# A change to a kernel

A Trainium2 kernel in Tile for eight cores. Each change is traced through the code before it is run; then its result is given, and at the end why.

## The reference

~~~python
import numpy as np
import jax
import jax.numpy as jnp
def _softmax(x, axis=-1):
    return jax.nn.softmax(x, axis=axis)
def _gelu(x):
    return jax.nn.gelu(x, approximate=True)
def _silu(x):
    return jax.nn.silu(x)
def _sigmoid(x):
    return jax.nn.sigmoid(x)
def _layernorm(x, axis=-1, eps=1e-05):
    m = jnp.mean(x, axis=axis, keepdims=True)
    v = jnp.var(x, axis=axis, keepdims=True)
    return (x - m) / jnp.sqrt(v + eps)
def _scatter_add(tgt, idx, src, axis=0):
    return tgt.at[idx].add(src)
def _segment_sum(src, seg, n):
    return jax.ops.segment_sum(src, seg, n)
kernel_name = 'mk_adj_ffn_d1_adj_r2_41131b'
def setup_float32(seed: int=0):
    np.random.seed(seed)
    _w = jnp.asarray
    def _rec_inputs():
        import jax
        import jax.numpy as jnp
        _gk = jax.random.key(0)
        x = -0.0005963 + 1.001 * jax.random.normal(jax.random.fold_in(_gk, 1), (1354, 256), jnp.float32)
        _w = (1.0 + jnp.arange(1354, dtype=jnp.float32)) ** (-0.5)
        _w = _w / _w.mean()
        _pij = jnp.clip(0.00295421 * _w[:, None] * _w[None, :], 0.0, 1.0)
        _a = jax.random.uniform(jax.random.fold_in(_gk, 2), (1354, 1354)) < _pij
        _af = _a.astype(jnp.float32)
        adj = _af
        return (x, adj)
    x, adj = _rec_inputs()
    def _L0_gnn_setup():
        import jax, jax.numpy as jnp
        import numpy as np
        N = 3072
        D_IN = 256
        D_OUT = 256
        DENSITY = 0.005
        key = jax.random.key(0)
        ks = jax.random.split(key, 12)
        x = jax.random.normal(ks[0], (N, D_IN), dtype=jnp.float32)
        adj_a = (jax.random.uniform(ks[1], (N, N)) < DENSITY).astype(jnp.float32)
        adj_b = (jax.random.uniform(ks[2], (N, N)) < DENSITY).astype(jnp.float32)
        W_sa = jax.random.normal(ks[3], (D_IN, D_OUT), dtype=jnp.float32) * (1.414 / np.sqrt(D_IN + D_OUT))
        a_sa = jax.random.normal(ks[4], (1, 2 * D_OUT), dtype=jnp.float32) * (1.414 / np.sqrt(1 + 2 * D_OUT))
        stdv = 1.0 / np.sqrt(D_OUT)
        W_gcnb = jax.random.uniform(ks[5], (D_IN, D_OUT), minval=-stdv, maxval=stdv, dtype=jnp.float32)
        b_gcnb = jax.random.uniform(ks[6], (D_OUT,), minval=-stdv, maxval=stdv, dtype=jnp.float32)
        s = 1.0 / np.sqrt(2 * D_IN)
        Wa = jax.random.uniform(ks[7], (1, 2 * D_IN), minval=-s, maxval=s, dtype=jnp.float32)
        ba = jax.random.uniform(ks[8], (1,), minval=-s, maxval=s, dtype=jnp.float32)
        Wb = jax.random.uniform(ks[9], (1, 2 * D_IN), minval=-s, maxval=s, dtype=jnp.float32)
        bb = jax.random.uniform(ks[10], (1,), minval=-s, maxval=s, dtype=jnp.float32)
        return {'x': x, 'adj_a': adj_a, 'adj_b': adj_b, 'W_sa': W_sa, 'a_sa': a_sa, 'W_gcnb': W_gcnb, 'b_gcnb': b_gcnb, 'Wa': Wa, 'ba': ba, 'Wb': Wb, 'bb': bb}
    _L0_gnn_all = _L0_gnn_setup()
    _L0_gnn_in = {k: v for k, v in _L0_gnn_all.items() if k in ('W_sa', 'a_sa', 'W_gcnb', 'b_gcnb', 'Wa', 'ba', 'Wb', 'bb')}
    del _L0_gnn_all
    def _L0_ffn_setup():
        import jax, jax.numpy as jnp
        import numpy as np
        E = 16
        K = 4
        NEG = jnp.float32(-1e+20)
        def _swiglu(x, w1, w2, w3):
            a = x @ w1
            return a * jax.nn.sigmoid(a) * (x @ w2) @ w3
        key = jax.random.key(0)
        ks = jax.random.split(key, 9)
        B, S, D, H = (32, 256, 256, 1365)
        s = 0.02
        return {'x': jax.random.normal(ks[0], (B, S, D), jnp.float32), 'gate_w': jax.random.normal(ks[1], (D, E), jnp.float32) * s, 'routing_bias': jnp.zeros((E,), jnp.float32), 'w1': jax.random.normal(ks[2], (E, D, H), jnp.float32) * s, 'w2': jax.random.normal(ks[3], (E, D, H), jnp.float32) * s, 'w3': jax.random.normal(ks[4], (E, H, D), jnp.float32) * s, 'sw1': jax.random.normal(ks[5], (D, H), jnp.float32) * s, 'sw2': jax.random.normal(ks[6], (D, H), jnp.float32) * s, 'sw3': jax.random.normal(ks[7], (H, D), jnp.float32) * s}
    _L0_ffn_all = _L0_ffn_setup()
    _L0_ffn_in = {k: v for k, v in _L0_ffn_all.items() if k in ('gate_w', 'routing_bias', 'w1', 'w2', 'w3', 'sw1', 'sw2', 'sw3')}
    del _L0_ffn_all
    return {'x': x, 'adj': adj, 'L0_gnn_W_sa': _L0_gnn_in['W_sa'], 'L0_gnn_a_sa': _L0_gnn_in['a_sa'], 'L0_gnn_W_gcnb': _L0_gnn_in['W_gcnb'], 'L0_gnn_b_gcnb': _L0_gnn_in['b_gcnb'], 'L0_gnn_Wa': _L0_gnn_in['Wa'], 'L0_gnn_ba': _L0_gnn_in['ba'], 'L0_gnn_Wb': _L0_gnn_in['Wb'], 'L0_gnn_bb': _L0_gnn_in['bb'], 'L0_ffn_gate_w': _L0_ffn_in['gate_w'], 'L0_ffn_routing_bias': _L0_ffn_in['routing_bias'], 'L0_ffn_w1': _L0_ffn_in['w1'], 'L0_ffn_w2': _L0_ffn_in['w2'], 'L0_ffn_w3': _L0_ffn_in['w3'], 'L0_ffn_sw1': _L0_ffn_in['sw1'], 'L0_ffn_sw2': _L0_ffn_in['sw2'], 'L0_ffn_sw3': _L0_ffn_in['sw3']}
def reference_float32(x, adj, L0_gnn_W_sa, L0_gnn_a_sa, L0_gnn_W_gcnb, L0_gnn_b_gcnb, L0_gnn_Wa, L0_gnn_ba, L0_gnn_Wb, L0_gnn_bb, L0_ffn_gate_w, L0_ffn_routing_bias, L0_ffn_w1, L0_ffn_w2, L0_ffn_w3, L0_ffn_sw1, L0_ffn_sw2, L0_ffn_sw3):
    import jax
    import jax.numpy as jnp
    def _L0_gnn_ref(x, adj_a, adj_b, W_sa, a_sa, W_gcnb, b_gcnb, Wa, ba, Wb, bb):
        import jax, jax.numpy as jnp
        import numpy as np
        N = 3072
        D_IN = 256
        D_OUT = 256
        DENSITY = 0.005
        type_sum_a = adj_a @ x
        type_sum_b = adj_b @ x
        attn_a = jax.nn.sigmoid(jnp.concatenate([type_sum_a, x], axis=1) @ Wa.T + ba)
        attn_b = jax.nn.sigmoid(jnp.concatenate([type_sum_b, x], axis=1) @ Wb.T + bb)
        h = x @ W_sa
        Hd = h.shape[1]
        s_left = h @ a_sa[0, :Hd]
        s_right = h @ a_sa[0, Hd:]
        scores = s_left[:, None] + s_right[None, :]
        e = jnp.where(adj_a != 0, jnp.exp(-jax.nn.leaky_relu(scores, 0.01)), 0.0)
        attn = e / (jnp.sum(e, axis=1, keepdims=True) + 1e-05)
        x_a = attn @ h
        x_b = adj_b @ (x @ W_gcnb) + b_gcnb
        return jax.nn.sigmoid(attn_a * x_a + attn_b * x_b)
    def _L0_ffn_ref(x, gate_w, routing_bias, w1, w2, w3, sw1, sw2, sw3):
        import jax, jax.numpy as jnp
        import numpy as np
        E = 16
        K = 4
        NEG = jnp.float32(-1e+20)
        def _swiglu(x, w1, w2, w3):
            a = x @ w1
            return a * jax.nn.sigmoid(a) * (x @ w2) @ w3
        gate_out = x @ gate_w + routing_bias
        top_v, top_i = jax.lax.top_k(gate_out, K)
        chosen = jax.nn.one_hot(top_i, E, dtype=x.dtype).sum(axis=-2)
        masked = jnp.where(chosen > 0, gate_out, NEG)
        probs = jax.nn.softmax(masked, axis=-1)
        weights = probs * chosen
        out = _swiglu(x, sw1, sw2, sw3)
        for e in range(E):
            out = out + _swiglu(x, w1[e], w2[e], w3[e]) * weights[..., e:e + 1]
        return out
    x = x + _L0_gnn_ref(_layernorm(x, axis=-1), adj, adj, L0_gnn_W_sa, L0_gnn_a_sa, L0_gnn_W_gcnb, L0_gnn_b_gcnb, L0_gnn_Wa, L0_gnn_ba, L0_gnn_Wb, L0_gnn_bb)
    x = x + _L0_ffn_ref(_layernorm(x, axis=-1)[None], L0_ffn_gate_w, L0_ffn_routing_bias, L0_ffn_w1, L0_ffn_w2, L0_ffn_w3, L0_ffn_sw1, L0_ffn_sw2, L0_ffn_sw3)[0]
    return x
_drawn_inputs = setup_float32
def setup_float32(seed=0):
    import zlib
    import numpy as np
    out = dict(_drawn_inputs(seed))
    spreads = {'L0_ffn_routing_bias': (0.0, 0.8)}
    factors = {'L0_gnn_a_sa': 2.923,
     'L0_gnn_b_gcnb': 8.0,
     'L0_gnn_Wa': 2.737,
     'L0_ffn_gate_w': 3.772,
     'L0_ffn_w1': 3.268,
     'L0_ffn_w2': 3.222,
     'L0_ffn_w3': 3.225}
    for name, (base, spread) in spreads.items():
        noise = np.random.default_rng([zlib.crc32(name.encode()), seed]).standard_normal(out[name].shape)
        drawn = base * np.exp(spread * noise) if base else spread * noise
        out[name] = jnp.asarray(drawn.astype(out[name].dtype))
    for name, factor in factors.items():
        out[name] = (out[name] * factor).astype(out[name].dtype)
    return out
def setup_inputs():
    return {k: jnp.asarray(v).astype(jnp.bfloat16) for k, v in setup_float32(0).items()}
def reference(**inputs):
    out = reference_float32(**{k: v.astype(jnp.float32) for k, v in inputs.items()})
    return jax.tree.map(lambda v: v.astype(jnp.bfloat16), out)
~~~

## The kernel

This version passes the check below.

~~~python
import concourse.bass as bass
from concourse import mybir
from concourse.masks import make_identity
BF = mybir.dt.bfloat16
F32 = mybir.dt.float32
ALU = mybir.AluOpType
ACT = mybir.ActivationFunctionType
AX = mybir.AxisListType
N, D, H, E = 1354, 256, 1365, 16
NT, LAST = 11, 74
OWN, HALF = 170, 85
HT = [128] * 10 + [85]
def input_shard_spec():
    return {}
def kernel(tc, ins, outs):
    nc = tc.nc
    out = outs[0]
    x, adj = ins["x"], ins["adj"]
    pid = nc.partition_id()
    with tc.sbuf_pool(name="const", bufs=1) as cp, \
         tc.sbuf_pool(name="work", bufs=2) as wp, \
         tc.sbuf_pool(name="wts", bufs=2) as wt, \
         tc.psum_pool(name="ps", bufs=2) as pp:
        start = pid * 169 + pid // 7
        ident = cp.tile([128, 128], BF, name="ident")
        make_identity(nc, ident[:])
        ident32 = cp.tile([128, 128], F32, name="ident32")
        make_identity(nc, ident32[:])
        xo = cp.tile([HALF, 2, D], BF, name="xo")
        nc.sync.dma_start(out=xo[:], in_=x[bass.ds(start, OWN), :].rearrange("(h p) d -> p h d", p=HALF))
        xa = cp.tile([128, NT, D], BF, name="xa")
        nc.sync.dma_start(out=xa[:, 0:10, :], in_=x[0:1280, :].rearrange("(k p) d -> p k d", p=128))
        nc.sync.dma_start(out=xa[:LAST, 10, :], in_=x[1280:N, :])
        ao = cp.tile([HALF, 2, N], BF, name="ao")
        nc.scalar.dma_start(out=ao[:], in_=adj[bass.ds(start, OWN), :].rearrange("(h p) d -> p h d", p=HALF))
        wsa = cp.tile([128, 2, D], BF, name="wsa")
        nc.scalar.dma_start(out=wsa[:], in_=ins["L0_gnn_W_sa"].rearrange("(k p) d -> p k d", p=128))
        wgc = cp.tile([128, 2, D], BF, name="wgc")
        nc.scalar.dma_start(out=wgc[:], in_=ins["L0_gnn_W_gcnb"].rearrange("(k p) d -> p k d", p=128))
        asab = cp.tile([128, 2 * D], BF, name="asab")
        nc.scalar.dma_start(out=asab[:], in_=ins["L0_gnn_a_sa"][0:1, :].to_broadcast([128, 2 * D]))
        bgc = cp.tile([HALF, D], BF, name="bgc")
        nc.scalar.dma_start(out=bgc[:], in_=ins["L0_gnn_b_gcnb"].rearrange("(o d) -> o d", o=1).to_broadcast([HALF, D]))
        wab = cp.tile([128, 4, 2], BF, name="wab")
        with nc.allow_non_contiguous_dma(reason="small"):
            nc.gpsimd.dma_start(out=wab[:, :, 0], in_=ins["L0_gnn_Wa"].rearrange("o (k p) -> p (o k)", p=128))
            nc.gpsimd.dma_start(out=wab[:, :, 1], in_=ins["L0_gnn_Wb"].rearrange("o (k p) -> p (o k)", p=128))
        bab = cp.tile([HALF, 2], BF, name="bab")
        nc.gpsimd.dma_start(out=bab[:, 0:1], in_=ins["L0_gnn_ba"].rearrange("(o d) -> o d", o=1).to_broadcast([HALF, 1]))
        nc.gpsimd.dma_start(out=bab[:, 1:2], in_=ins["L0_gnn_bb"].rearrange("(o d) -> o d", o=1).to_broadcast([HALF, 1]))
        gw = cp.tile([128, 2, E], BF, name="gw")
        nc.gpsimd.dma_start(out=gw[:], in_=ins["L0_ffn_gate_w"].rearrange("(k p) e -> p k e", p=128))
        rb = cp.tile([HALF, E], BF, name="rb")
        nc.gpsimd.dma_start(out=rb[:], in_=ins["L0_ffn_routing_bias"].rearrange("(o d) -> o d", o=1).to_broadcast([HALF, E]))
        gw32 = cp.tile([128, 2, E], F32, name="gw32")
        nc.vector.tensor_copy(out=gw32[:], in_=gw[:])
        mhalf = cp.tile([128, 1], F32, name="mhalf")
        nc.vector.memset(mhalf[:], -0.5)
        ones = cp.tile([128, 1], BF, name="ones")
        nc.vector.memset(ones[:], 1.0)
        def layernorm(src, dst, rows, tag):
            st = wp.tile([128, 6], F32, tag="bnst")
            nc.vector.bn_stats(out=st[:rows], in_=src)
            mv = wp.tile([128, 2], F32, tag="bnmv")
            nc.vector.bn_aggr(out=mv[:rows], in_=st[:rows])
            rs = wp.tile([128, 1], F32, tag="bnrs")
            nc.vector.tensor_scalar(out=rs[:rows], in0=mv[:rows, 1:2], scalar1=1e-5, scalar2=None, op0=ALU.add)
            nc.gpsimd.tensor_tensor(out=rs[:rows], in0=rs[:rows], in1=mhalf[:rows], op=ALU.pow)
            nc.vector.tensor_scalar(out=dst, in0=src, scalar1=mv[:rows, 0:1], scalar2=rs[:rows], op0=ALU.subtract, op1=ALU.mult)
        xn = cp.tile([128, NT, D], BF, name="xn")
        xno = cp.tile([HALF, 2, D], BF, name="xno")
        for h in range(2):
            layernorm(xo[:, h, :], xno[:, h, :], HALF, "o")
        for k in range(NT):
            r = 128 if k < 10 else LAST
            layernorm(xa[:r, k, :], xn[:r, k, :], r, "a")
        v = cp.tile([128, 2, 2], F32, name="v")
        junk = cp.tile([128, D], F32, name="junk")
        for k in range(2):
            for s in range(2):
                nc.vector.tensor_tensor(out=junk[:], in0=wsa[:, k, :], in1=asab[:, s * D:(s + 1) * D], op=ALU.mult)
                nc.vector.reduce_sum(out=v[:, k, s:s + 1], in_=junk[:], axis=AX.X)
        vb = cp.tile([128, 2, 2], BF, name="vb")
        nc.vector.tensor_copy(out=vb[:], in_=v[:])
        xoT = cp.tile([128, 2, OWN], BF, name="xoT")
        for k in range(2):
            for h in range(2):
                pt = pp.tile([128, HALF], BF, tag="tr")
                nc.tensor.transpose(pt[:], xno[:, h, k * 128:(k + 1) * 128], ident[:HALF, :HALF])
                nc.scalar.copy(out=xoT[:, k, h * HALF:(h + 1) * HALF], in_=pt[:])
        vlb = cp.tile([128, 2, 128], BF, name="vlb")
        for k in range(2):
            nc.vector.tensor_copy(out=vlb[:, k, :], in_=v[:, k, 0:1].to_broadcast([128, 128]))
        psl = pp.tile([128, OWN], F32, tag="a")
        for k in range(2):
            nc.tensor.matmul(psl[:], lhsT=vlb[:, k, :], rhs=xoT[:, k, :], start=(k == 0), stop=(k == 1))
        slb = cp.tile([128, OWN], F32, name="slb")
        nc.vector.tensor_copy(out=slb[:], in_=psl[:])
        psr = pp.tile([128, NT], F32, tag="b")
        for k in range(NT):
            r = 128 if k < 10 else LAST
            xt = wp.tile([128, 2, 128], BF, tag="xt")
            for d in range(2):
                pt = pp.tile([128, 128], BF, tag="tr")
                nc.tensor.transpose(pt[:, :r], xn[:r, k, d * 128:(d + 1) * 128], ident[:r, :r])
                nc.scalar.copy(out=xt[:, d, :r], in_=pt[:, :r])
            for d in range(2):
                nc.tensor.matmul(psr[:r, k:k + 1], lhsT=xt[:, d, :r], rhs=vb[:, d, 1:2], start=(d == 0), stop=(d == 1))
        sr = cp.tile([128, NT], F32, name="sr")
        nc.vector.tensor_copy(out=sr[:, 0:10], in_=psr[:, 0:10])
        nc.vector.tensor_copy(out=sr[:LAST, 10:11], in_=psr[:LAST, 10:11])
        ea = cp.tile([128, NT, 2 * OWN], BF, name="ea")
        for k in range(NT):
            r = 128 if k < 10 else LAST
            for h in range(2):
                pt = pp.tile([128, HALF], BF, tag="tr")
                nc.tensor.transpose(pt[:r, :], ao[:, h, k * 128:k * 128 + r], ident[:HALF, :HALF])
                nc.scalar.copy(out=ea[:r, k, OWN + h * HALF:OWN + (h + 1) * HALF], in_=pt[:r, :])
            s = wp.tile([128, OWN], F32, tag="s")
            nc.vector.tensor_scalar(out=s[:r], in0=slb[:r], scalar1=sr[:r, k:k + 1], scalar2=None, op0=ALU.add)
            s2 = wp.tile([128, OWN], F32, tag="s2")
            nc.vector.scalar_tensor_tensor(out=s2[:r], in0=s[:r], scalar=0.01, in1=s[:r], op0=ALU.mult, op1=ALU.max)
            ex = wp.tile([128, OWN], BF, tag="ex")
            nc.scalar.activation(out=ex[:r], in_=s2[:r], func=ACT.Exp, scale=-1.0)
            nc.vector.scalar_tensor_tensor(out=ea[:r, k, 0:OWN], in0=ea[:r, k, OWN:2 * OWN], scalar=0.0, in1=ex[:r], op0=ALU.not_equal, op1=ALU.mult)
        eaT = cp.tile([128, 2, 2 * OWN], BF, name="eaT")
        for d in range(2):
            ps = pp.tile([128, 2 * OWN], F32, tag="a")
            for k in range(NT):
                r = 128 if k < 10 else LAST
                nc.tensor.matmul(ps[:], lhsT=xn[:r, k, d * 128:(d + 1) * 128], rhs=ea[:r, k, :], start=(k == 0), stop=(k == NT - 1))
            nc.scalar.copy(out=eaT[:, d, :], in_=ps[:])
        y = cp.tile([HALF, 2, D], F32, name="y")
        xn2 = cp.tile([HALF, 2, D], F32, name="xn2")
        w = cp.tile([HALF, 2, E], F32, name="w")
        xT = cp.tile([128, 2, OWN], BF, name="xT")
        xT32 = cp.tile([128, 2, OWN], F32, name="xT32")
        for h in range(2):
            hs = slice(h * HALF, (h + 1) * HALF)
            hs2 = slice(OWN + h * HALF, OWN + (h + 1) * HALF)
            pd = pp.tile([HALF, 4], F32, tag="b")
            for k in range(NT):
                r = 128 if k < 10 else LAST
                nc.tensor.matmul(pd[:, 0:1], lhsT=ea[:r, k, hs], rhs=ones[:r], start=(k == 0), stop=(k == NT - 1))
            pg = pp.tile([HALF, 4], F32, tag="b")
            for k in range(4):
                nc.tensor.matmul(pg[:, 0:2], lhsT=(eaT[:, k, hs2] if k < 2 else xoT[:, k - 2, hs]), rhs=wab[:, k, :], start=(k == 0), stop=(k == 3))
            pa = pp.tile([HALF, D], F32, tag="a")
            for k in range(2):
                nc.tensor.matmul(pa[:], lhsT=eaT[:, k, hs], rhs=wsa[:, k, :], start=(k == 0), stop=(k == 1))
            pb = pp.tile([HALF, D], F32, tag="a")
            for k in range(2):
                nc.tensor.matmul(pb[:], lhsT=eaT[:, k, hs2], rhs=wgc[:, k, :], start=(k == 0), stop=(k == 1))
            g = wp.tile([HALF, 2], F32, tag="g")
            nc.vector.tensor_tensor(out=g[:], in0=pg[:, 0:2], in1=bab[:], op=ALU.add)
            nc.scalar.activation(out=g[:], in_=g[:], func=ACT.Tanh, scale=0.5)
            nc.vector.tensor_scalar(out=g[:], in0=g[:], scalar1=0.5, scalar2=0.5, op0=ALU.mult, op1=ALU.add)
            den = wp.tile([HALF, 1], F32, tag="den")
            nc.vector.tensor_scalar(out=den[:], in0=pd[:, 0:1], scalar1=1e-5, scalar2=None, op0=ALU.add)
            nc.vector.reciprocal(out=den[:], in_=den[:])
            nc.vector.tensor_tensor(out=den[:], in0=den[:], in1=g[:, 0:1], op=ALU.mult)
            zb = wp.tile([HALF, D], F32, tag="zb")
            nc.vector.tensor_tensor(out=zb[:], in0=pb[:], in1=bgc[:], op=ALU.add)
            nc.vector.tensor_scalar(out=zb[:], in0=zb[:], scalar1=g[:, 1:2], scalar2=None, op0=ALU.mult)
            nc.vector.scalar_tensor_tensor(out=zb[:], in0=pa[:], scalar=den[:], in1=zb[:], op0=ALU.mult, op1=ALU.add)
            nc.scalar.activation(out=zb[:], in_=zb[:], func=ACT.Tanh, scale=0.5)
            nc.vector.tensor_scalar(out=zb[:], in0=zb[:], scalar1=0.5, scalar2=0.5, op0=ALU.mult, op1=ALU.add)
            nc.vector.tensor_tensor(out=y[:, h, :], in0=zb[:], in1=xo[:, h, :], op=ALU.add)
            layernorm(y[:, h, :], xn2[:, h, :], HALF, "o")
            for k in range(2):
                pt = pp.tile([128, HALF], F32, tag="tr")
                nc.tensor.transpose(pt[:], xn2[:, h, k * 128:(k + 1) * 128], ident32[:HALF, :HALF])
                nc.scalar.copy(out=xT32[:, k, hs], in_=pt[:])
                nc.vector.tensor_copy(out=xT[:, k, hs], in_=pt[:])
            pq = pp.tile([HALF, E], F32, tag="b")
            for k in range(2):
                nc.tensor.matmul(pq[:], lhsT=xT32[:, k, hs], rhs=gw32[:, k, :], start=(k == 0), stop=(k == 1))
            lg = wp.tile([HALF, E], F32, tag="lg")
            nc.vector.tensor_tensor(out=lg[:], in0=pq[:], in1=rb[:], op=ALU.add)
            m8 = wp.tile([HALF, 8], F32, tag="m8")
            nc.vector.max(out=m8[:], in_=lg[:])
            nm = wp.tile([HALF, 1], F32, tag="nm")
            nc.vector.tensor_scalar(out=nm[:], in0=m8[:, 0:1], scalar1=-1.0, scalar2=None, op0=ALU.mult)
            ex = wp.tile([HALF, E], F32, tag="exg")
            nc.scalar.activation(out=ex[:], in_=lg[:], func=ACT.Exp, bias=nm[:])
            nc.vector.scalar_tensor_tensor(out=ex[:], in0=lg[:], scalar=m8[:, 3:4], in1=ex[:], op0=ALU.is_ge, op1=ALU.mult)
            sm = wp.tile([HALF, 1], F32, tag="sm")
            nc.vector.reduce_sum(out=sm[:], in_=ex[:], axis=AX.X)
            nc.vector.reciprocal(out=sm[:], in_=sm[:])
            nc.vector.tensor_scalar(out=w[:, h, :], in0=ex[:], scalar1=sm[:], scalar2=None, op0=ALU.mult)
        for e in range(-1, E):
            if e < 0:
                s1, s2_, s3 = ins["L0_ffn_sw1"], ins["L0_ffn_sw2"], ins["L0_ffn_sw3"]
            else:
                s1, s2_, s3 = ins["L0_ffn_w1"][e], ins["L0_ffn_w2"][e], ins["L0_ffn_w3"][e]
            w1 = wt.tile([128, 2, H], BF, tag="w1")
            nc.sync.dma_start(out=w1[:], in_=s1.rearrange("(k p) h -> p k h", p=128))
            w2 = wt.tile([128, 2, H], BF, tag="w2")
            nc.sync.dma_start(out=w2[:], in_=s2_.rearrange("(k p) h -> p k h", p=128))
            w3 = wt.tile([128, 11, D], BF, tag="w3")
            nc.sync.dma_start(out=w3[:, 0:10, :], in_=s3[0:1280, :].rearrange("(k p) d -> p k d", p=128))
            nc.sync.dma_start(out=w3[:85, 10, :], in_=s3[1280:H, :])
            hT = wp.tile([128, 11, OWN], BF, tag="hT")
            for t in range(11):
                m = HT[t]
                pa = pp.tile([128, OWN], F32, tag="a")
                for k in range(2):
                    nc.tensor.matmul(pa[:m], lhsT=w1[:, k, t * 128:t * 128 + m], rhs=xT[:, k, :], start=(k == 0), stop=(k == 1))
                pb = pp.tile([128, OWN], F32, tag="b")
                for k in range(2):
                    nc.tensor.matmul(pb[:m], lhsT=w2[:, k, t * 128:t * 128 + m], rhs=xT[:, k, :], start=(k == 0), stop=(k == 1))
                sg = wp.tile([128, OWN], F32, tag="sg")
                nc.scalar.activation(out=sg[:m], in_=pa[:m], func=ACT.Silu)
                nc.vector.tensor_tensor(out=hT[:m, t, :], in0=sg[:m], in1=pb[:m], op=ALU.mult)
            for h in range(2):
                po = pp.tile([HALF, D], F32, tag="a")
                for t in range(11):
                    m = HT[t]
                    nc.tensor.matmul(po[:], lhsT=hT[:m, t, h * HALF:(h + 1) * HALF], rhs=w3[:m, t, :], start=(t == 0), stop=(t == 10))
                nc.vector.scalar_tensor_tensor(out=y[:, h, :], in0=po[:], scalar=(1.0 if e < 0 else w[:, h, e:e + 1]), in1=y[:, h, :], op0=ALU.mult, op1=ALU.add)
        mine = cp.tile([HALF, 2, D], BF, name="mine")
        nc.vector.tensor_copy(out=mine[:], in_=y[:])
        every = cp.tile([HALF, 8, 2, D], BF, name="every")
        with tc.collective(replica_groups=[list(range(8))], shared_outs=[every[:]], sems=1) as cc:
            (recv,) = cc.sems
            cc.remote_dma_broadcast_einops(every[:], mine[:], remote_sem=recv, repeat="R p h d -> S p R h d")
            cc.wait_inc(recv, 16, acquire=[every[:]])
        for h in range(2):
            rows = HALF - h
            nc.sync.dma_start(out=out[0:1183, :].rearrange("(r q) d -> q r d", q=169)[h * HALF:h * HALF + rows], in_=every[:rows, 0:7, h, :])
        nc.scalar.dma_start(out=out[1183:1184, :], in_=every[84:85, 6, 1, :])
        nc.scalar.dma_start(out=out[1184:N, :].rearrange("(h p) d -> p h d", p=HALF), in_=every[:, 7])
~~~

## The check

Each version is built for the chip and then run in the instruction-level simulator with its race detector on. The run must end, and the outputs must be finite and agree with the reference within bounds. A version can fail by a data race, a semaphore race, a deadlock, NaN or inf, wrong values, a read of memory that it has not written, or a refusal by the build. The simulator fills memory that was never written with NaN and refuses most reads of bytes that still belong to an earlier tile. Tile gives a tile its slot at its first write; tiles of one tag take their slots in the order in which the code first writes them, while other ready work may be reordered; a deadlock over slots is found when the kernel is built.

## Change 1, to the kernel above

~~~diff
--- before.py
+++ after.py
@@ -10,6 +10,11 @@
 NT, LAST = 11, 74
 OWN, HALF = 170, 85
 HT = [128] * 10 + [85]
+S, HS, NP, BIG, DUM = 216, 108, 5, 16384.0, 1360
+TAB = DUM + S
+FL = 340
+U32, I32 = mybir.dt.uint32, mybir.dt.int32
+ET = mybir.EngineType
 def input_shard_spec():
     return {}
 def kernel(tc, ins, outs):
@@ -19,7 +24,7 @@
     pid = nc.partition_id()
     with tc.sbuf_pool(name="const", bufs=1) as cp, \
          tc.sbuf_pool(name="work", bufs=2) as wp, \
-         tc.sbuf_pool(name="wts", bufs=2) as wt, \
+         tc.sbuf_pool(name="wts", bufs=1) as wt, \
          tc.psum_pool(name="ps", bufs=2) as pp:
         start = pid * 169 + pid // 7
         ident = cp.tile([128, 128], BF, name="ident")
@@ -58,6 +63,67 @@
         nc.vector.memset(mhalf[:], -0.5)
         ones = cp.tile([128, 1], BF, name="ones")
         nc.vector.memset(ones[:], 1.0)
+        W = []
+        for j in range(NP):
+            W.append((wt.tile([128, 2, H], BF, name=f"w1_{j}"), wt.tile([128, 2, H], BF, name=f"w2_{j}"), wt.tile([128, 11, D], BF, name=f"w3_{j}")))
+        W.append(W[0])
+        def load_expert(j, e):
+            w1, w2, w3 = W[j]
+            if e is None:
+                s1, s2_, s3 = ins["L0_ffn_sw1"], ins["L0_ffn_sw2"], ins["L0_ffn_sw3"]
+            else:
+                s1, s2_, s3 = (ins["L0_ffn_w%d" % i][bass.ds(e, 1)].rearrange("o a b -> (o a) b") for i in (1, 2, 3))
+            nc.sync.dma_start(out=w1[:], in_=s1.rearrange("(k p) h -> p k h", p=128))
+            nc.sync.dma_start(out=w2[:], in_=s2_.rearrange("(k p) h -> p k h", p=128))
+            nc.sync.dma_start(out=w3[:, 0:10, :], in_=s3[0:1280, :].rearrange("(k p) d -> p k d", p=128))
+            nc.sync.dma_start(out=w3[:85, 10, :], in_=s3[1280:H, :])
+        load_expert(0, None)
+        load_expert(1, pid * 2)
+        load_expert(2, pid * 2 + 1)
+        ohs = cp.tile([128, NP, E], F32, name="ohs")
+        offs = cp.tile([128, NP], F32, name="offs")
+        gio = cp.tile([128, 8, 3], F32, name="gio")
+        nc.gpsimd.iota(gio[:], pattern=[[1, 8], [8, 3]], base=0, channel_multiplier=0, allow_small_or_imprecise_dtypes=True)
+        g3 = cp.tile([128, 3], F32, name="g3")
+        nc.vector.tensor_copy(out=g3[:], in_=gio[:, bass.ds(pid, 1), :].rearrange("p o j -> p (o j)"))
+        eio = cp.tile([128, E], F32, name="eio")
+        nc.gpsimd.iota(eio[:], pattern=[[1, E]], base=0, channel_multiplier=0, allow_small_or_imprecise_dtypes=True)
+        eoh = cp.tile([128, 2, E], F32, name="eoh")
+        nc.gpsimd.iota(eoh[:], pattern=[[-1, 2], [1, E]], base=0, channel_multiplier=0, allow_small_or_imprecise_dtypes=True)
+        c2 = cp.tile([128, 1], F32, name="c2")
+        nc.vector.tensor_scalar(out=c2[:], in0=g3[:, 0:1], scalar1=2.0, scalar2=None, op0=ALU.mult)
+        nc.vector.tensor_scalar(out=ohs[:, 0:2, :], in0=eoh[:], scalar1=c2[:], scalar2=None, op0=ALU.is_equal)
+        nc.vector.memset(offs[:, 0:2], BIG)
+        iof = cp.tile([128, S], F32, name="iof")
+        nc.gpsimd.iota(iof[:], pattern=[[1, S]], base=0, channel_multiplier=0, allow_small_or_imprecise_dtypes=True)
+        iob = cp.tile([128, S], BF, name="iob")
+        nc.vector.tensor_copy(out=iob[:], in_=iof[:])
+        ndum = cp.tile([HS, 2], F32, name="ndum")
+        nc.gpsimd.iota(ndum[:], pattern=[[-HS, 2]], base=-DUM, channel_multiplier=-1, allow_small_or_imprecise_dtypes=True)
+        onesm = cp.tile([HALF, 128], BF, name="onesm")
+        nc.vector.memset(onesm[:], 1.0)
+        um = cp.tile([HALF, 128], BF, name="um")
+        nc.vector.memset(um[:], 1.0)
+        nc.gpsimd.affine_select(out=um[:], in_=um[:], pattern=[[1, 128]], compare_op=ALU.is_gt, fill=0.0, base=0, channel_multiplier=-1)
+        valid = cp.tile([HALF, 16], BF, name="valid")
+        nc.vector.memset(valid[:], 1.0)
+        vv = valid[:, 0:12].rearrange("p (r t) -> p r t", t=2)[:, :, 1]
+        nc.gpsimd.affine_select(out=vv, in_=vv, pattern=[[0, 6]], compare_op=ALU.is_gt, fill=0.0, base=HALF - 1, channel_multiplier=-1)
+        aux = cp.tile([HALF, 16, 19], BF, name="aux")
+        auf = cp.tile([HALF, 16, 2], F32, name="auf")
+        nc.gpsimd.iota(auf[:, :, 0], pattern=[[1, 16]], base=0, channel_multiplier=0, allow_small_or_imprecise_dtypes=True)
+        nc.gpsimd.iota(auf[:, :, 1], pattern=[[0, 16]], base=0, channel_multiplier=1, allow_small_or_imprecise_dtypes=True)
+        nc.vector.tensor_copy(out=aux[:, :, 16:18], in_=auf[:])
+        nc.vector.memset(aux[:, :, 18:19], 1.0)
+        M = cp.tile([HALF, 17, E], BF, name="M")
+        nc.vector.memset(M[:, 16, :], 0.0)
+        tab = nc.dram_tensor("tab", [TAB, D], BF)
+        acc = nc.dram_tensor("acc", [TAB, D], BF)
+        zero = cp.tile([HALF, 16, D], BF, name="zero")
+        nc.gpsimd.memset(zero[:], 0.0)
+        nc.scalar.dma_start(out=acc[0:DUM, :].rearrange("(s p) d -> p s d", p=HALF), in_=zero[:])
+        nc.scalar.dma_start(out=acc[DUM:TAB, :].rearrange("(p k) d -> p k d", k=3), in_=zero[:72, 0:3, :])
+        nc.scalar.dma_start(out=tab[DUM:TAB, :].rearrange("(p k) d -> p k d", k=3), in_=zero[:72, 0:3, :])
         def layernorm(src, dst, rows, tag):
             st = wp.tile([128, 6], F32, tag="bnst")
             nc.vector.bn_stats(out=st[:rows], in_=src)
@@ -188,45 +254,131 @@
             nc.vector.reduce_sum(out=sm[:], in_=ex[:], axis=AX.X)
             nc.vector.reciprocal(out=sm[:], in_=sm[:])
             nc.vector.tensor_scalar(out=w[:, h, :], in0=ex[:], scalar1=sm[:], scalar2=None, op0=ALU.mult)
-        for e in range(-1, E):
-            if e < 0:
-                s1, s2_, s3 = ins["L0_ffn_sw1"], ins["L0_ffn_sw2"], ins["L0_ffn_sw3"]
-            else:
-                s1, s2_, s3 = ins["L0_ffn_w1"][e], ins["L0_ffn_w2"][e], ins["L0_ffn_w3"][e]
-            w1 = wt.tile([128, 2, H], BF, tag="w1")
-            nc.sync.dma_start(out=w1[:], in_=s1.rearrange("(k p) h -> p k h", p=128))
-            w2 = wt.tile([128, 2, H], BF, tag="w2")
-            nc.sync.dma_start(out=w2[:], in_=s2_.rearrange("(k p) h -> p k h", p=128))
-            w3 = wt.tile([128, 11, D], BF, tag="w3")
-            nc.sync.dma_start(out=w3[:, 0:10, :], in_=s3[0:1280, :].rearrange("(k p) d -> p k d", p=128))
-            nc.sync.dma_start(out=w3[:85, 10, :], in_=s3[1280:H, :])
-            hT = wp.tile([128, 11, OWN], BF, tag="hT")
-            for t in range(11):
-                m = HT[t]
-                pa = pp.tile([128, OWN], F32, tag="a")
-                for k in range(2):
-                    nc.tensor.matmul(pa[:m], lhsT=w1[:, k, t * 128:t * 128 + m], rhs=xT[:, k, :], start=(k == 0), stop=(k == 1))
-                pb = pp.tile([128, OWN], F32, tag="b")
-                for k in range(2):
-                    nc.tensor.matmul(pb[:m], lhsT=w2[:, k, t * 128:t * 128 + m], rhs=xT[:, k, :], start=(k == 0), stop=(k == 1))
-                sg = wp.tile([128, OWN], F32, tag="sg")
-                nc.scalar.activation(out=sg[:m], in_=pa[:m], func=ACT.Silu)
-                nc.vector.tensor_tensor(out=hT[:m, t, :], in0=sg[:m], in1=pb[:m], op=ALU.mult)
-            for h in range(2):
-                po = pp.tile([HALF, D], F32, tag="a")
-                for t in range(11):
-                    m = HT[t]
-                    nc.tensor.matmul(po[:], lhsT=hT[:m, t, h * HALF:(h + 1) * HALF], rhs=w3[:m, t, :], start=(t == 0), stop=(t == 10))
-                nc.vector.scalar_tensor_tensor(out=y[:, h, :], in0=po[:], scalar=(1.0 if e < 0 else w[:, h, e:e + 1]), in1=y[:, h, :], op0=ALU.mult, op1=ALU.add)
-        mine = cp.tile([HALF, 2, D], BF, name="mine")
-        nc.vector.tensor_copy(out=mine[:], in_=y[:])
-        every = cp.tile([HALF, 8, 2, D], BF, name="every")
+        mine = cp.tile([HALF, 2, D + E], BF, name="mine")
+        nc.vector.tensor_copy(out=mine[:, :, 0:D], in_=xn2[:])
+        nc.vector.tensor_copy(out=mine[:, :, D:], in_=w[:])
+        every = cp.tile([HALF, 8, 2, D + E], BF, name="every")
         with tc.collective(replica_groups=[list(range(8))], shared_outs=[every[:]], sems=1) as cc:
             (recv,) = cc.sems
             cc.remote_dma_broadcast_einops(every[:], mine[:], remote_sem=recv, repeat="R p h d -> S p R h d")
             cc.wait_inc(recv, 16, acquire=[every[:]])
-        for h in range(2):
-            rows = HALF - h
-            nc.sync.dma_start(out=out[0:1183, :].rearrange("(r q) d -> q r d", q=169)[h * HALF:h * HALF + rows], in_=every[:rows, 0:7, h, :])
-        nc.scalar.dma_start(out=out[1183:1184, :], in_=every[84:85, 6, 1, :])
-        nc.scalar.dma_start(out=out[1184:N, :].rearrange("(h p) d -> p h d", p=HALF), in_=every[:, 7])
+        ev = every[:].rearrange("p r h d -> p (r h) d")
+        nc.scalar.dma_start(out=tab[0:DUM, :].rearrange("(s p) d -> p s d", p=HALF), in_=ev[:, :, 0:D])
+        def ffn(j, xt, n, halves, evac):
+            w1, w2, w3 = W[j]
+            hT = wp.tile([128, 11, S], BF, tag="hT")
+            for t in range(11):
+                m = HT[t]
+                pa = pp.tile([128, S], F32, tag="a")
+                for k in range(2):
+                    nc.tensor.matmul(pa[:m, :n], lhsT=w1[:, k, t * 128:t * 128 + m], rhs=xt[:, k, :], start=(k == 0), stop=(k == 1))
+                pb = pp.tile([128, S], F32, tag="b")
+                for k in range(2):
+                    nc.tensor.matmul(pb[:m, :n], lhsT=w2[:, k, t * 128:t * 128 + m], rhs=xt[:, k, :], start=(k == 0), stop=(k == 1))
+                sg = wp.tile([128, S], F32, tag="sg")
+                nc.scalar.activation(out=sg[:m, :n], in_=pa[:m, :n], func=ACT.Silu)
+                nc.vector.tensor_tensor(out=hT[:m, t, :n], in0=sg[:m, :n], in1=pb[:m, :n], op=ALU.mult)
+            r = n // halves
+            for h in range(halves):
+                po = pp.tile([128, D], F32, tag="o")
+                for t in range(11):
+                    m = HT[t]
+                    nc.tensor.matmul(po[:r], lhsT=hT[:m, t, h * r:(h + 1) * r], rhs=w3[:m, t, :], start=(t == 0), stop=(t == 10))
+                evac(h, po)
+        nc.vector.scalar_tensor_tensor(out=M[:, 0:16, :], in0=ev[:, :, D:], scalar=0.0, in1=valid[:].unsqueeze(2).to_broadcast([HALF, 16, E]), op0=ALU.is_gt, op1=ALU.mult)
+        prk = pp.tile([128, 17, E], F32, tag="o")
+        nc.tensor.matmul(prk[:].rearrange("p s e -> p (s e)"), lhsT=um[:], rhs=M[:].rearrange("p s e -> p (s e)"), start=True, stop=False)
+        for s in range(16):
+            nc.tensor.matmul(prk[:, s + 1:17, :], lhsT=onesm[:], rhs=M[:, s:s + 1, :].to_broadcast([HALF, 16 - s, E]), start=False, stop=(s == 15))
+        Z = cp.tile([HALF, 16, E], F32, name="Z")
+        nc.vector.scalar_tensor_tensor(out=Z[:], in0=prk[:HALF, 0:16, :], scalar=-BIG, in1=M[:, 0:16, :], op0=ALU.add, op1=ALU.mult)
+        nc.vector.tensor_copy(out=aux[:, :, 0:E], in_=ev[:, :, D:])
+        nb = cp.tile([128, E], F32, name="nb")
+        nc.vector.tensor_scalar(out=nb[:], in0=prk[:, 16, :], scalar1=1.0 / S, scalar2=0.5 - 0.5 / S, op0=ALU.mult, op1=ALU.add)
+        nc.vector.tensor_scalar(out=nb[:], in0=nb[:], scalar1=8388608.0, scalar2=None, op0=ALU.add)
+        nc.vector.tensor_scalar(out=nb[:], in0=nb[:], scalar1=-8388609.0, scalar2=0.0, op0=ALU.add, op1=ALU.max)
+        incl = cp.tile([128, E], F32, name="incl")
+        nc.vector.tensor_tensor_scan(out=incl[:], data0=nb[:], data1=nb[:], initial=0.0, op0=ALU.add, op1=ALU.bypass)
+        excl = cp.tile([128, E], F32, name="excl")
+        nc.vector.tensor_tensor(out=excl[:], in0=incl[:], in1=nb[:], op=ALU.subtract)
+        oh = ohs[:, 2:5, :]
+        lo = cp.tile([128, 3, E], F32, name="lo")
+        g3b = g3[:].unsqueeze(2).to_broadcast([128, 3, E])
+        nc.vector.tensor_tensor(out=lo[:], in0=incl[:].unsqueeze(1).to_broadcast([128, 3, E]), in1=g3b, op=ALU.is_gt)
+        nc.vector.tensor_tensor(out=oh, in0=excl[:].unsqueeze(1).to_broadcast([128, 3, E]), in1=g3b, op=ALU.is_le)
+        nc.vector.tensor_tensor(out=oh, in0=oh, in1=lo[:], op=ALU.mult)
+        ej = cp.tile([128, 3], F32, name="ej")
+        nc.vector.tensor_tensor(out=lo[:], in0=oh, in1=eio[:].unsqueeze(1).to_broadcast([128, 3, E]), op=ALU.mult)
+        nc.vector.reduce_sum(out=ej[:], in_=lo[:], axis=AX.X)
+        eji = cp.tile([128, 3], I32, name="eji")
+        nc.vector.tensor_copy(out=eji[:], in_=ej[:])
+        for j in range(3):
+            load_expert(3 + j, nc.values_load(eji[0:1, j:j + 1], engines=[ET.SP], min_val=0, max_val=E - 1))
+        b0 = cp.tile([128, 3], F32, name="b0")
+        nc.vector.tensor_tensor(out=lo[:], in0=oh, in1=excl[:].unsqueeze(1).to_broadcast([128, 3, E]), op=ALU.mult)
+        nc.vector.reduce_sum(out=b0[:], in_=lo[:], axis=AX.X)
+        nc.vector.tensor_tensor(out=b0[:], in0=b0[:], in1=g3[:], op=ALU.subtract)
+        nc.vector.tensor_scalar(out=offs[:, 2:5], in0=b0[:], scalar1=float(S), scalar2=BIG - S, op0=ALU.mult, op1=ALU.add)
+        def prep(j):
+            zs = wp.tile([HALF, 16, E], F32, tag="zs")
+            nc.vector.tensor_tensor(out=zs[:], in0=Z[:], in1=ohs[:HALF, j:j + 1, :].to_broadcast([HALF, 16, E]), op=ALU.mult)
+            q = wp.tile([HALF, 16], F32, tag="q")
+            nc.vector.reduce_sum(out=q[:], in_=zs[:], axis=AX.X)
+            nc.vector.tensor_scalar(out=q[:], in0=q[:], scalar1=offs[:HALF, j:j + 1], scalar2=None, op0=ALU.add)
+            P = wp.tile([HALF, 16, S], BF, tag="P")
+            for s in range(16):
+                nc.vector.tensor_scalar(out=P[:, s, :], in0=iob[:HALF], scalar1=q[:, s:s + 1], scalar2=None, op0=ALU.is_equal)
+            pr = pp.tile([HS, 2, 19], F32, tag="tr")
+            for h in range(2):
+                for s in range(16):
+                    nc.tensor.matmul(pr[:, h, :], lhsT=P[:, s, h * HS:(h + 1) * HS], rhs=aux[:, s, :], start=(s == 0), stop=(s == 15))
+            rs = wp.tile([HS, 2, 19], F32, tag="rs")
+            nc.vector.tensor_copy(out=rs[:], in_=pr[:])
+            wv = wp.tile([HS, 2, E], F32, tag="wv")
+            nc.vector.tensor_tensor(out=wv[:], in0=rs[:, :, 0:E], in1=ohs[:HS, j:j + 1, :].to_broadcast([HS, 2, E]), op=ALU.mult)
+            ws = wp.tile([HS, 2], F32, tag="ws")
+            nc.vector.reduce_sum(out=ws[:], in_=wv[:], axis=AX.X)
+            rid = wp.tile([HS, 2], F32, tag="rid")
+            nc.vector.scalar_tensor_tensor(out=rid[:], in0=rs[:, :, 16], scalar=float(HALF), in1=rs[:, :, 17], op0=ALU.mult, op1=ALU.add)
+            dm = wp.tile([HS, 2], F32, tag="dm")
+            nc.vector.scalar_tensor_tensor(out=dm[:], in0=rs[:, :, 18], scalar=-1.0, in1=ndum[:], op0=ALU.add, op1=ALU.mult)
+            ri = wp.tile([HS, 2], I32, tag="ri")
+            nc.vector.tensor_tensor(out=ri[:], in0=rid[:], in1=dm[:], op=ALU.add)
+            xg = wp.tile([HS, 2, D], BF, tag="xg")
+            for h in range(2):
+                nc.gpsimd.indirect_dma_start(out=xg[:, h, :], out_offset=None, in_=tab[:, :], in_offset=bass.IndirectOffsetOnAxis(ap=ri[:, h:h + 1].bitcast(U32), axis=0))
+            return xg, ws, ri
+        def expert(j, pre):
+            xg, ws, ri = pre
+            xt = wp.tile([128, 2, S], BF, tag="xtg")
+            pt = pp.tile([128, 2, S], BF, tag="tr")
+            for h in range(2):
+                for k in range(2):
+                    nc.tensor.transpose(pt[:, k, h * HS:(h + 1) * HS], xg[:, h, k * 128:(k + 1) * 128], ident[:HS, :HS])
+            nc.scalar.copy(out=xt[:], in_=pt[:])
+            ys = wp.tile([HS, 2, D], BF, tag="ys")
+            def evac(h, po):
+                nc.vector.tensor_scalar(out=ys[:, h, :], in0=po[:HS], scalar1=ws[:, h:h + 1], scalar2=None, op0=ALU.mult)
+                nc.gpsimd.indirect_dma_start(out=acc[:, :], out_offset=bass.IndirectOffsetOnAxis(ap=ri[:, h:h + 1].bitcast(U32), axis=0), in_=ys[:, h, :], in_offset=None, compute_op=ALU.add)
+            ffn(j + 1, xt, S, 2, evac)
+        pre = prep(0)
+        yb = cp.tile([HALF, 2, D], BF, name="yb")
+        ffn(0, xT, OWN, 2, lambda h, po: nc.vector.tensor_tensor(out=yb[:, h, :], in0=po[:HALF], in1=y[:, h, :], op=ALU.add))
+        nc.scalar.dma_start(out=acc[bass.ds(pid * OWN, OWN), :].rearrange("(h p) d -> p h d", p=HALF), in_=yb[:])
+        for j in range(NP):
+            nxt = prep(j + 1) if j + 1 < NP else None
+            expert(j, pre)
+            pre = nxt
+        gat = cp.tile([128, 8, FL], BF, name="gat")
+        shard = cp.tile([128, FL], BF, name="shard")
+        with tc.collective(replica_groups=[list(range(8))], shared_outs=[shard[:], gat[:]], shared_ins=[acc[:, :]], sems=2) as cc:
+            s0, s1 = cc.sems
+            inc = cc.remote_dma_broadcast_einops(shard[:], acc[0:DUM, :].flatten().rearrange("(q f) -> q f", f=FL), remote_sem=s0, reduce="R (S p) f -> S p f", op=ALU.add, sizes={"S": 8})
+            cc.wait_inc(s0, inc, acquire=[shard[:]], acquire_for_writing=[acc[:, :]])
+            inc = cc.remote_dma_broadcast_einops(gat[:], shard[:], remote_sem=s1, repeat="R p f -> S p R f")
+            cc.wait_inc(s1, inc, acquire=[gat[:]])
+        of = out[:, :].flatten()
+        st = 169 * D
+        nc.sync.dma_start(out=of[0:6 * st].rearrange("(r e) -> r e", r=6)[:, 0:127 * FL].rearrange("r (p f) -> p r f", f=FL), in_=gat[0:127, 0:6, :])
+        nc.scalar.dma_start(out=of[6 * st:N * D].rearrange("(r p f) -> p r f", r=2, f=FL), in_=gat[:, 6:8, :])
+        nc.sync.dma_start(out=of[0:6 * st].rearrange("(r e) -> r e", r=6)[:, 127 * FL:].unsqueeze(0), in_=gat[127:128, 0:6, 0:st - 127 * FL])
~~~

### Trace

1. Hunks in order.
- Constants: S=216, HS=108, NP=5, BIG=16384, DUM=1360, TAB=1576, FL=340.
- Pool `wts` goes to `bufs=1`.
- Setup: five weight triples in `W` with `W.append(W[0])`, `load_expert`, the first three loads, iotas, masks, `aux`, `M`, DRAM `tab` and `acc`, and zero fills.
- FFN: the dense loop over 17 weight sets goes. In come a broadcast of `xn2` and `w`, ranking in `prk` (tag "o"), three dynamic loads, `prep`, `expert` and `ffn`.
- Tail: `acc` is reduced over cores into `shard`, gathered into `gat`, and stored.

2. Space. One weight triple is 5460+5460+5632 = 16552 bytes, so five take 82760. The large constants are `xa` and `xn` 11264, `ao` 5416, `ea` 7480, `zero` 8192, `every` 8704, `gat` 5440; the rest of the constants are near 25 KB. Doubled work tags are led by `P` 13824 and `hT` 9504, with about 20 KB more. The sum is near 195 KB, under the roughly 208 KiB the Trainium skill's SBUF page gives as usable. PSUM tags are tr, a, b, o, two buffers each: 8 banks. The largest tile is [128,340] F32, 1360 bytes, within one 2 KiB bank.

3. Row coverage. Cores 0 to 6 start at pid*169, core 7 at 1184. Row 169 of cores 0 to 5 repeats the next core's first row. `valid` has 12 entries viewed as r,t with t=1 chosen, and the affine select keeps 84-p>0, so p=84 becomes 0 for ranks 0 to 5. Core 6 keeps row 1183. Each token is routed once.

4. Ranking. `um` is kept where column minus partition > 0, so the first matmul gives earlier partitions of the same slot. It covers all 17 columns with `start=True`. The sixteen following ones add M[s] to columns s+1..16: for s=0 columns 1..16, for s=7 columns 8..16, for s=15 column 16. Column 16 is the total per expert. One clearing matmul opens the bank, as the skill's PSUM page requires. Closed.

5. Does q land right? `Z` = (rank-BIG)*M, and for the fixed blocks `offs` = BIG, so a chosen token gives its rank and any other 16384. For an extra block g, `offs` = BIG + 216*(excl-g) - 216, so q = rank - 216*(1+g-excl), the right window. With no block assigned, q is at least 16384 - 216*24 = 11200, which matches nothing in 0..215. `iob` up to 215 is exact in BF16.

6. Is the block count right? For n=216: 1 + 0.5 - 0.5/216 = 1.4977; adding 2^23 rounds to 1, minus 1 gives 0. For n=217: 1.0046+0.4977 = 1.5023 rounds to 2, giving 1. Zero tokens give max(-1,0)=0. Good.

7. Gather and scatter indices. Row id = 85*slot + partition, from `aux` columns 16 and 17. An empty row has count 0, so dm = -1*ndum = 1360 + 108h + p, up to 1575, inside TAB. Indices within one scatter are therefore unique, which the skill's DMA page demands. `tab` and `acc` dummy rows are filled: 72*3 = 216 rows.

8. Does `pr` lose its first half when h=1 starts? That start clears bits over the bank but not data, and h=0 has finished accumulating. Its values remain readable. Closed.

9. Slots. `prep(j+1)` is written before `expert(j)`, so two generations of `xg`, `ws` and `ri` live at once, with two buffers. When `prep(j+2)` comes, `expert(j)` has been written. The tags do not lock.

10. Weights: which set does each FFN read? The loads are, in code order, `load_expert(0, None)` (the shared expert into W[0]), `load_expert(1, pid * 2)`, `load_expert(2, pid * 2 + 1)`. Later `for j in range(3): load_expert(3 + j, ...)` runs with 3, 4, 5. W has six entries, and W[5] is W[0] by `W.append(W[0])`. So j=2 writes a routed expert into the same three tiles that hold the shared expert.

11. Is the shared expert consumed before that overwrite? Its only use is `ffn(0, xT, OWN, 2, ...)`, written after `pre = prep(0)`, which is itself after the load loop. Between `load_expert(0, None)` and `load_expert(5, ...)` no line reads W[0]. The definitions of `ffn` and `expert` in between only define functions; they issue nothing.

12. What does the tracker then do? Dependencies follow the order in which accesses are written. The second load into W[0] is ordered after the first as write after write, and the matmuls of `ffn(0)` are ordered after the second load as read after write. This is no race and no stale-tile read: the tile is the same live object, never released. `ffn(0)` reads `ins["L0_ffn_w1"][ej[2]]` and its partners on every schedule. If no third block exists, `ej[2]` is 0, which is routed expert 0.

13. Size of the error. The shared weights have spread 0.02; the routed ones are about 3.2 times that, 0.065. With a normalised 256-wide input, the shared a is about 0.32 and the routed one about 1.03. The shared output is of order 0.05, the routed one of order 1 or more. `yb` = po + y carries that unweighted into every row of `acc`. Could the values be infinite? No, the magnitudes are small and all bytes are written; rows 85..127 of `w3[:, 10]` are not read since m=85.

14. The remaining places. `expert(4)` calls `ffn(5, ...)`, which rightly wants the third extra block. The output shards: 170*256 = 43520 = 128*340; ranks 0 to 5 store 127*340+84 = 43264 = 169*256 elements, and ranks 6 and 7 together 340 rows = 87040 elements. These agree. The indirect accumulate follows the zero fill and the `yb` store through accesses to `acc` in code order. The skill's DMA page warns that overlapping accumulates lose updates; ordering here rests on tracking of `acc`, which is named in each access.

15. Forecast. Operands looked legal: GpSimd touches only SBUF, and vector instructions take one PSUM input each. The certain fault is step 11: the shared expert's weights are replaced before their only read, giving finite but clearly wrong outputs. A build refusal over a dynamic or BF16 accumulating access is only possible, not shown by the lines. Wrong values is the forecast.

Verdict before the run: it gives wrong values (chance of passing: 4 in 100).

### Result

The version gave wrong values.

~~~text
AssertionError: relative error 1.060571e+00 > 2e-2
assert 1.0605706447356924 < 0.02
~~~

## Trying a fix

Steps 10 to 12 found this fault: `load_expert(5, ...)` refills W[0] before `ffn(0, ...)` reads it. The relative error 1.060571 against 2e-2 fits step 13's unweighted routed output. With this alias, the repair must place that third load after `ffn(0, ...)`; loads 3 and 4 may stay.

~~~diff
--- before.py
+++ after.py
@@ -313,5 +313,5 @@
         eji = cp.tile([128, 3], I32, name="eji")
         nc.vector.tensor_copy(out=eji[:], in_=ej[:])
-        for j in range(3):
+        for j in range(2):
             load_expert(3 + j, nc.values_load(eji[0:1, j:j + 1], engines=[ET.SP], min_val=0, max_val=E - 1))
         b0 = cp.tile([128, 3], F32, name="b0")
@@ -365,4 +365,5 @@
         yb = cp.tile([HALF, 2, D], BF, name="yb")
         ffn(0, xT, OWN, 2, lambda h, po: nc.vector.tensor_tensor(out=yb[:, h, :], in0=po[:HALF], in1=y[:, h, :], op=ALU.add))
+        load_expert(5, nc.values_load(eji[0:1, 2:3], engines=[ET.SP], min_val=0, max_val=E - 1))
         nc.scalar.dma_start(out=acc[bass.ds(pid * OWN, OWN), :].rearrange("(h p) d -> p h d", p=HALF), in_=yb[:])
         for j in range(NP):
~~~

In code order the shared matmuls now read W[0] first, the third block's load waits for them, and `ffn(5, ...)` reads that load. `eji` is a constant-pool tile and stays live, and no tile or space is added. The ranking, windows and row indices recount correctly. The remaining risk is a second numeric fault that the large error hid, such as bf16 rounding in `acc` or the scan's bypass. Chance of passing: 86 in 100.

The patched version passed the check.

The run confirms that moving the third load behind `ffn(0, ...)` is enough for the simulator's check; the patched version was not run on a chip. The patch cures the fault. Each of the three tiles of W[0] can now be refilled only after the shared expert's matmuls have read that tile, which any right order with this alias requires. Another place to mend is `ffn(0, ...)` itself, which could be written before the load loop, with all three loads left in it.

## Why change 1 failed

Dependencies on a live tile follow the order in which the code writes the accesses. A reader gets the last write that the code places before it, under whichever list entry that write was made; the alias comes from `W.append(W[0])`. Before the change each pass of the dense loop wrote its own loads and then their readers, so no later load could come between them. The waits are part of the built program, so a chip too would be given the newer weights.

The trace in hindsight. Steps 10 to 12 decided it: the alias, the missing read between the two loads, and the ordered overwrite.

Step 13 is false in "carries that unweighted into every row of `acc`": each core stores `yb` to `acc[bass.ds(pid * OWN, OWN), :]`, 170 of its 1576 rows; only the sum over eight cores covers rows 0 to 1359. Step 11 is false in placing the definition of `expert` between the two loads: of the two only `ffn` is defined there, and `def expert(j, pre)` follows the load loop; its conclusion is unaffected.

The block-count steps passed over `tensor_tensor_scan` with `ALU.bypass`, on which `excl` in step 5 rests. The patched version keeps that line and passed, so it was no second fault in this check. There are 1354·4 = 5416 routed rows, more than the 16·216 = 3456 that the fixed blocks hold, so extra blocks that depend on the scan were in use.

The build doubt of step 15 is settled: the build accepted the accumulating access and the dynamic loads. Step 14's layout sums and its accumulate into `acc` also stand in the patched version.

To carry over. When a prefetch list reuses an earlier entry's tiles for a later load, check that the code writes the earlier entry's last read before that load; ordered accesses raise no error and simply deliver the newer weights.
